# A change to a kernel

A Trainium2 kernel in raw Bass. Each change is traced through the code before it is run; then its result is given, and at the end why.

## The inputs

From the reference program:

~~~python
kernel_name = 'mk_decoder_preln_d2_seqx_r4_00a3cb'
~~~

The reference program's inputs, by name, type and shape:

~~~text
x: float32 [4, 512, 256]
ctx_1024: float32 [4, 1024, 256]
L0_attn_Wq: float32 [256, 256]
L0_attn_bq: float32 [256]
L0_attn_Wk: float32 [256, 256]
L0_attn_bk: float32 [256]
L0_attn_Wv: float32 [256, 256]
L0_attn_bv: float32 [256]
L0_xattn_gamma_media: float32 [256]
L0_xattn_beta_media: float32 [256]
L0_xattn_gamma_lat: float32 [256]
L0_xattn_beta_lat: float32 [256]
L0_xattn_Wq: float32 [256, 1024]
L0_xattn_bq: float32 [1024]
L0_xattn_Wkv: float32 [256, 2048]
L0_xattn_bkv: float32 [2048]
L0_xattn_Wo: float32 [1024, 256]
L0_xattn_bo: float32 [256]
L0_ffn_w1: float32 [1024, 256]
L0_ffn_conv_w: float32 [1024, 1, 3]
L0_ffn_conv_b: float32 [1024]
L0_ffn_w2: float32 [256, 1024]
L1_attn_Wq: float32 [256, 256]
L1_attn_bq: float32 [256]
L1_attn_Wk: float32 [256, 256]
L1_attn_bk: float32 [256]
L1_attn_Wv: float32 [256, 256]
L1_attn_bv: float32 [256]
L1_attn_Wo: float32 [256, 256]
L1_attn_bo: float32 [256]
L1_xattn_Wq: float32 [256, 256]
L1_xattn_bq: float32 [256]
L1_xattn_Wk: float32 [256, 256]
L1_xattn_bk: float32 [256]
L1_xattn_Wv: float32 [256, 256]
L1_xattn_bv: float32 [256]
L1_xattn_Wo: float32 [256, 256]
L1_xattn_bo: float32 [256]
L1_ffn_Wg: float32 [256, 8]
L1_ffn_bg: float32 [8]
L1_ffn_W1: float32 [8, 256, 256]
L1_ffn_b1: float32 [8, 256]
L1_ffn_W2: float32 [8, 256, 256]
L1_ffn_b2: float32 [8, 256]
~~~

## The kernel

This version passes the check below. Parts that the changes do not touch are left out, as marked.

~~~python
import concourse.bass as bass
import numpy as np
from concourse import mybir
from contextlib import ExitStack
F32 = mybir.dt.float32
F16 = mybir.dt.float16
BF16 = mybir.dt.bfloat16
ALU = mybir.AluOpType
ACT = mybir.ActivationFunctionType
AX = mybir.AxisListType
B, S, D = 4, 512, 256
NCTX = 1024
P = 128
NT = S // P
DC = D // P
# ... lines 16 to 21 left out
LH, LD = 16, 16
# ... lines 23 to 27 left out
NE = 8
BL = 64
# ... lines 30 to 59 left out
        self.sem = ctx.enter_context(nc.semaphore(name))
        self.per_batch, self.credit = per_batch, credit
    def at(self, b, n):
        return b * self.per_batch + n + self.credit
class Order:
    def __init__(self, eng, sem):
        self.eng, self.sem, self.n = eng, sem, 0
# ... lines 67 to 69 left out
    def wait(self, lag=0):
# ... lines 71 to 74 left out
def decoder(nc, x_dram, ctx_dram, ctxT_dram, w_dram, moe_in, tern_in, col_in, row_in, b2_in, mask_in,
            rope_q_in, rope_k_in, ident_in, ident16_in, out):
    c_ = ExitStack()
    with c_:
        def sb(name, shape, dt=F32):
            return c_.enter_context(nc.sbuf_tensor(name, shape, dt))
        def sig(name, per_batch=0, credit=0):
            return Signal(nc, c_, name, per_batch, credit)
# ... lines 83 to 87 left out
        yT = tuple(t[:, :, BL:BL + S] for t in y_pad)
# ... lines 89 to 120 left out
        class Layout:
            def __init__(self, at=0):
                self.at = at
            def take(self, shape, dt=F32):
                n = int(np.prod(shape)) * (4 if dt == F32 else 2)
                assert n % 4 == 0 and self.at + n <= ARENA, (self.at, n)
                v = arena[:, self.at // 4:(self.at + n) // 4]
                self.at += n
                if dt != F32:
                    v = v.bitcast(dt)
                names = "abcd"[:len(shape)]
                if len(shape) > 1:
                    v = v.rearrange("p (" + " ".join(names) + ") -> p " + " ".join(names),
                                    **{k: s for k, s in zip(names, shape)})
                return v
            def pair(self, shape):
                return self.take(shape, F16), self.take(shape, F16)
        lay = Layout()
# ... lines 139 to 147 left out
        lay = Layout(14336)
# ... lines 149 to 152 left out
        lay = Layout(30720)
# ... lines 154 to 156 left out
        lay = Layout(51200)
        av = lay.pair([NT + 1, D])
        assert lay.at <= 57344
        lay = Layout(8192)
# ... lines 161 to 167 left out
        lay = Layout(69632)
# ... lines 169 to 171 left out
        lay = Layout()
        xpT[0] = lay.pair([KT_TILES, P])
        assert lay.at <= 8192
        lay = Layout()
        hp = lay.take([3, S + 2])
        conv = lay.take([2, 3, S])
        g = lay.take([NM, S])
        gt = lay.take([2, HID])
        gi = lay.take([2, HID], F16)
        gq = lay.take([NM, S], F16)
        lay = Layout()
# ... lines 183 to 189 stand in the diff
        VW = LD + 1
        v17 = lay.take([NCTX // P, LH, VW])
        o32 = lay.take([2, S])
        raw_last = lay.take([HE])
        assert lay.at <= 57344
        lay = Layout(57344)
        craw = arena[:, lay.at // 4:lay.at // 4 + DC * NCTX].rearrange("p (a b) -> p a b", a=DC)
        pr_ = lay.take([RING, S])
        ks = lay.take([LH // 2, NCTX], F16)
        assert lay.at == 98304
        sh = lay.take([2, 2, P], F16)
        lay = Layout()
# ... lines 202 to 209 left out
        ps = c_.enter_context(nc.psum_tensor("ps", [P, 8, 512], F32))
# ... lines 211 to 222 left out
        sel_mm, k_st, q_st = sig("sel_mm", 32), sig("k_st", LH), sig("q_st", LH)
# ... lines 224 to 226 left out
        c_t, c_aff, c_hi, c_lo = sig("c_t", 4), sig("c_aff", 4), sig("c_hi", 4), sig("c_lo", 4)
# ... lines 228 to 234 left out
        NU = 7 * XH
        NTI = NT * XH
        u_mm, u_hi, u_lo = sig("u_mm", NU), sig("u_hi", NU), sig("u_lo", NU, 1)
# ... lines 238 to 243 left out
        g_scale, g_scaled = sig("g_scale", NT), sig("g_scaled", NT)
        g_t, g_quant, gq_t, gq_done = sig("g_t", NT), sig("g_quant", NT), sig("gq_t", NT), sig("gq_done", NT)
# ... lines 246 to 252 stand in the diff
        sh_in = sig("sh_in", 2 * GROUPS * 64)
        b_mm, b_exp, pv_mm = sig("b_mm", 192), sig("b_exp", 192), sig("pv_mm", 8 * 48)
# ... lines 255 to 258 left out
        e_h, e_gelu, e_split, e_y, e_added = (sig("e_h", 2 * NE), sig("e_gelu", 2 * NE),
                                              sig("e_split", NE, 1), sig("e_y", NE), sig("e_added", NE, 1))
        dve_own = sig("dve_own")
        def W(name, c, n0, n):
            width = next(w_ for k_, _, w_ in RESIDENT if k_ == name)
            at = OFF[name] + c * width + n0
            return wh[:, bass.ds(at, n)], wl[:, bass.ds(at, n)]
        def C(name, i=0):
            return col[:, bass.ds(COL[name] + i, 1)]
        def R(name, n=D):
            return row[:, ROW[name]:ROW[name] + n]
        def both(pair, *at):
            return tuple(t[at] for t in pair)
# ... lines 272 to 278 left out
        FIRST = (0, 1, 4, 5, 3, 2, 6)
        CTX_DST = [both(cT, slice(None), slice(None), slice(512 * k, 512 * k + 512)) for k in range(3)]
# ... lines 281 to 286 stand in the diff
        XO_AT = ((7, 0), (7, 1), (0, 0), (1, 0))
        class Mode:
# ... lines 289 to 315 left out
            def part(self, a):
                g_, r = divmod(a, self.per_group)
                pp, r = divmod(r, NT * self.nch)
# ... lines 319 to 325 stand in the diff
        @block.sync
        def _(sp):
# ... lines 328 to 332 left out
            for k in range(WCH):
                if k == 2:
                    for dst, src in [(col, col_in), (row, row_in), (b2, b2_in), (ident, ident_in), (ident16, ident16_in)]:
                        sp.dma_start(dst[:], src).then_inc(const_in.sem, 16)
# ... lines 337 to 341 left out
            for dst, src in [(rope_q, rope_q_in), (rope_k, rope_k_in)]:
                sp.dma_start(dst[:], src).then_inc(table_in.sem, 16)
            sp.wait_ge(w_lo.sem, WCH + 1)
            sp.wait_ge(t_done.sem, 2)
            def transpose_hi(b, n, s_, later):
# ... lines 347 to 349 left out
                sp.dma_start_transpose(xpT[s_][0], xq[s_][0]).then_inc(th_in[s_].sem, 16)
            def transpose_lo(b, n, s_):
                sp.wait_ge(s_lo.sem, s_lo.at(b, n + 1))
                sp.dma_start_transpose(xpT[s_][1], xq[s_][1]).then_inc(tl_in[s_].sem, 16)
            for b in range(B):
# ... lines 355 to 384 left out
                sp.wait_ge(e_added.sem, e_added.at(b, NE))
# ... lines 386 to 388 left out
        def _(pool):
            nc.gpsimd.memset(ones, 1.0).then_inc(pads_set.sem, 1)
            for t in (*y_pad, *akT_pad):
                nc.gpsimd.memset(t[:, :, 0:BL], 0.0).then_inc(pads_set.sem, 1)
                nc.gpsimd.memset(t[:, :, BL + S:], 0.0).then_inc(pads_set.sem, 1)
            nc.gpsimd.memset(sel[:], 0.0).then_inc(pads_set.sem, 1)
# ... lines 395 to 404 stand in the diff
                for c in range(DC):
                    nc.gpsimd.tensor_copy(crT[0][:, c, :], craw[:, c, :]).then_inc(cr_hi.sem, 1)
                for c in range(DC):
                    pool.wait_ge(cr_hi.sem, cr_hi.at(b, c + 1))
                    nc.gpsimd.tensor_tensor(crT[1][:, c, :], craw[:, c, :], crT[0][:, c, :], ALU.subtract).then_inc(cr_lo.sem, 1)
            def split_experts(b):
                pool.wait_ge(raw_in.sem, raw_in.at(b, 32))
                for k in range(2 * NE):
# ... lines 413 to 416 left out
                    nc.gpsimd.tensor_tensor(ew[:, k, 1, :], raw[k], ew[:, k, 0, :], ALU.subtract).then_inc(ew_lo.sem, 1)
# ... lines 418 to 429 left out
            context_rstd(0)
            next_rstd(0)
# ... lines 432 to 438 stand in the diff
                        pool.wait_ge(var_ready.sem, var_ready.at(b, NORM_AT[k] + part + 1))
                        nc.gpsimd.tensor_tensor(rstd[:, at], ve[:, at], col[:, COL["half"]:COL["half"] + n], ALU.pow)\
                          .then_inc(rstd_ready.sem, 1)
# ... lines 442 to 449 stand in the diff
                if b < B - 1:
# ... lines 451 to 454 left out
        def _(pe):
            mm = nc.tensor.matmul
            def product(out_, pairs):
                last, n = None, len(pairs)
                for k, ((lh, ll), (rh, rl_)) in enumerate(pairs):
                    mm(out_, lh, rh, start=(k == 0), stop=False)
                    mm(out_, lh, rl_, start=False, stop=False)
                    last = mm(out_, ll, rh, start=False, stop=(k == n - 1))
                return last
            def first_product(b, k, out_, pairs, y_left, hi_=y_hi, lo_=y_lo):
                for c, ((lh, ll), (rh, rl_)) in enumerate(pairs):
                    pe.wait_ge(hi_.sem, hi_.at(b, 2 * k + c + 1))
                    mm(out_, lh, rh, start=(c == 0), stop=False)
                    mm(out_, lh if y_left else ll, rl_ if y_left else rh, start=False, stop=False)
                for c, ((lh, ll), (rh, rl_)) in enumerate(pairs):
                    pe.wait_ge(lo_.sem, lo_.at(b, 2 * k + c + 1))
                    last = mm(out_, ll if y_left else lh, rh if y_left else rl_, start=False, stop=(c == DC - 1))
                return last
            def keep_warm(n, bank):
                for _ in range(n):
                    mm(ps[:, bank, :], ident16[:], wh[:, 0:512], start=True, stop=True)
            def transpose_y(b, k, at=(0, 1)):
                for i in range(NT):
                    pe.wait_ge(y_ready.sem, y_ready.at(b, Y_FIRST[k] + i + 1))
                    for c in range(DC):
                        last = nc.tensor.transpose(ps[:, at[c], P * i:P * i + P], y[:, i, P * c:P * c + P], ident[:])
                        if i == NT - 1:
                            last.then_inc(y_t.sem, 1)
# ... lines 483 to 505 left out
            mm(ps[:, 0, 0:2], ones, wsum[:], start=True, stop=True).then_inc(t_all.sem, 1)
            def window_keys(t, js):
                for j in js:
                    name, m = ("aq", "ak")[j // 2], j % 2
                    d_, pairs = ps[:, (Q_BANK + K_BANK)[j], :], [(W(name, c, P * m, P), both(yT, slice(None), c)) for c in range(DC)]
# ... lines 511 to 569 left out
            def project(h, tiles):
                for i in tiles:
                    (oh, ol), (wh_, wl_) = both(oT, slice(None), h, slice(P * i, P * i + P)), W("xo", h, 0, D)
                    bank, half = XO_AT[i]
                    d_ = ps[:, bank, D * half:D * half + D]
# ... lines 575 to 655 left out
            def bitnet(b):
# ... lines 657 to 687 left out
                for j in range(NT + 1):
                    if j < NT:
# ... lines 690 to 692 left out
                        dst = ps[:, j % 2, :].bitcast(F16)
# ... lines 694 to 731 left out
            def turned_scores(b, mode, t, j):
                n, g_, kt = 4 * t + j, t // mode.nkt, t % mode.nkt
                pp, e = divmod(j, 2)
                if t + j == 0:
                    pe.wait_ge(k_st.sem, k_st.at(b, LH // 2 * (mode.m + 1)))
                    pe.wait_ge(q_st.sem, q_st.at(b, LH // 2 * (mode.m + 1)))
# ... lines 738 to 765 left out
            def self_product(b, j):
                name, m = ("sk", "sq")[j % 2], j // 2
                pairs = [(W(name, c, P * m, P), both(yT, slice(None), c)) for c in range(DC)]
                last = product(ps[:, 4 + j, :], pairs) if j else first_product(b, 2, ps[:, 4, :], pairs, False)
                last.then_inc(lq_mm.sem, 1)
            def self_value(b, i):
                if i == 0:
                    pe.wait_ge(lq_lo.sem, lq_lo.at(b, 2 * DC))
                last = product(ps[:, 6 + i // 2, D * (i % 2):D * (i % 2) + D],
                               [(both(yT, slice(None), c, slice(P * i, P * i + P)), W("sv", c, 0, D)) for c in range(DC)])
                if i % 2:
                    last.then_inc(lv_mm.sem, 1)
# ... lines 778 to 783 stand in the diff
                    last.then_inc(lv_mm.sem, 1)
            def select(d_, src, kinds, p_, t0):
                c, jj = divmod(p_, 4)
                for part in range(2):
                    last = mm(d_, sel[:, kinds + part, jj, :], src[part][:, c, t0:t0 + 512], start=(part == 0), stop=(part == 1))
# ... lines 789 to 811 stand in the diff
                    self_product(b, 3)
                elif a in SELF_SELECT:
                    select_k(b, 0, SELF_SELECT.index(a) + 1)
                    select_q(b, 0, SELF_SELECT.index(a) + 1)
# ... lines 816 to 822 stand in the diff
                    cross_value(b, CROSS_VALUE.index(a))
            def attend(b, m_):
                mode = MODES[m_]
                for a in range(mode.upto(0)):
                    slots(b, mode, a, a + 1)
                    (between_self, between_cross)[m_](b, a)
                for t in range(mode.steps):
                    for half in range(2):
                        for j in range(2):
                            turned_scores(b, mode, t, 2 * half + j)
                        slots(b, mode, mode.upto(2 * t + half), mode.upto(2 * t + half + 1))
                        if 2 * t + half == mode.last_shift:
                            shift_slot(b, mode, GROUPS - 1)
                        if mode.output_after(2 * t + half) is not None:
                            output_slot(b, mode, mode.output_after(2 * t + half))
                        if t >= 2:
                            weigh(b, mode, t - 2, half)
                    if t == mode.steps - 2:
                        pe.wait_ge(sl_free.sem, sl_free.at(b, mode.slot0 + mode.n_slots))
                        transpose_chunk(0, 0)
# ... lines 843 to 856 stand in the diff
                    last = product(d_, pairs) if i else first_product(b, 3 + 2 * m_, d_, pairs, True)
                    last.then_inc(lx_mm.sem, 1)
            def self_attention(b):
                pe.wait_ge(var_ready.sem, var_ready.at(b, NORM_AT[2] + 1))
                keep_warm(4, 4)
                transpose_y(b, 2)
                keep_warm(6, 4)
                self_product(b, 0)
                self_product(b, 1)
                select_k(b, 0, 0)
# ... lines 867 to 890 stand in the diff
                for m in range(DC):
                    last = product(ps[:, 2 * par + m, :],
                                   [(tuple(ewc[:, bass.ds(2 * e * EW + HE * part + D * c + P * m, P)] for part in range(2)),
                                     both(zT, slice(None), c)) for c in range(DC)])
                    last.then_inc(e_h.sem, 1)
            def expert_out(b, e, par):
                pe.wait_ge(e_split.sem, e_split.at(b, e + 1))
                if e < NE - 1:
                    pe.wait_ge(e_added.sem, e_added.at(b, e))
# ... lines 900 to 905 left out
            def routed(b):
# ... lines 907 to 912 left out
                for i in range(NT):
                    d_, pairs = ps[:, 2, NE * i:NE * i + NE], [(both(zT, slice(None), c, slice(P * i, P * i + P)),
# ... lines 915 to 927 left out
                for i in range(NT):
                    d_ = ps[:, 4 + i // 2, D * (i % 2):D * (i % 2) + D]
# ... lines 930 to 960 left out
        def _(act):
            A = nc.scalar.activation
            for k in range(WCH):
                act.wait_ge(w_in[k].sem, 16)
                A(wh[:, WC * k:WC * k + WC], stage[:, k, :], ACT.Copy).then_inc(w_hi.sem, 1)
            act.wait_ge(const_in.sem, 16 * 5)
            A(b2h[:], b2[:], ACT.Copy).then_inc(b2_hi.sem, 1)
# ... lines 968 to 1065 left out
            def latent(b):
# ... lines 1067 to 1069 left out
                A(CTX_DST[2][0][:, 1, :], ps[:, LAT_AT[1], :], ACT.Identity, bias=C("bl", 1), scale=C("gl", 1)).then_inc(y_hi.sem, 1)
                act.wait_ge(aff_done.sem, aff_done.at(b, 1))
                A(CTX_DST[2][0][:, 0, :], aff[:, 0, :], ACT.Copy).then_inc(y_hi.sem, 1)
# ... lines 1073 to 1083 left out
            def bitnet(b):
                load_table(1, ACT.Silu)
                split_hi(b, 1, yT)
                def silu(m):
                    act.wait_ge(h_conv.sem, h_conv.at(b, m + 1))
                    A(g[:, m, :], conv[:, m % 2, 2, :], ACT.Silu).then_inc(h_silu.sem, 1)
                for m in range(NM):
# ... lines 1091 to 1093 left out
                    A(hp[:, m % 3, 1:1 + S], ps[:, 2 + m % 2, :], ACT.Copy, scale=mw[:, 0:1]).then_inc(h_pad.sem, 1)
# ... lines 1095 to 1114 left out
            def attend(b, m_):
                mode = MODES[m_]
                if m_ == 0:
                    act.wait_ge(cr_lo.sem, cr_lo.at(b, DC))
                def copy_output(g_):
                    act.wait_ge(pv_mm.sem, pv_mm.at(b, 8 * (mode.step0 + (g_ + 1) * mode.nkt)))
                    A(o32[:, g_ % 2, :], ps[:, 7, :], ACT.Copy).then_inc(o_copied.sem, 1)
                for n in range(mode.tiles):
                    g_, past = divmod(n - 4 * 2, 4 * mode.nkt)
                    if g_ >= 1 and past == 0:
                        copy_output(g_ - 1)
                    act.wait_ge(b_mm.sem, b_mm.at(b, mode.tile0 + n + 1))
                    if n >= RING:
                        act.wait_ge(pv_mm.sem, pv_mm.at(b, 8 * (mode.step0 + (n - RING) // 4 + 1)))
                    A(pr_[:, n % RING, :], ps[:, 4 + n % 3, :], ACT.Exp).then_inc(b_exp.sem, 1)
# ... lines 1130 to 1143 stand in the diff
                A((dk[0][:, c, 0:S], dq[0][:, c, :])[j % 2], ps[:, 4 + j, :], ACT.Identity, bias=C(("sbk", "sbq")[j % 2], c))\
                    .then_inc(lq_hi.sem, 1)
            def stacked_k(b, m_, p_):
                act.wait_ge(sel_mm.sem, sel_mm.at(b, LH * m_ + 2 * p_ + 1))
                n = (S, NCTX)[m_]
                A(ks[:, p_, 0:n], banks(4, 1 + m_), ACT.Identity, bias=k_pad[:]).then_inc(k_st.sem, 1)
            def stacked_q(b, m_, p_):
                act.wait_ge(sel_mm.sem, sel_mm.at(b, LH * m_ + 2 * p_ + 2))
                A(qs[:, p_, :], ps[:, 5 + m_, :], ACT.Copy, scale=(LD ** -0.5, 1.0)[m_]).then_inc(q_st.sem, 1)
            def self_attention(b):
# ... lines 1154 to 1165 left out
                        values_hi(b, 0, 0, 6)
                values_hi(b, 1, 1, 7)
# ... lines 1168 to 1177 stand in the diff
                    stacked_k(b, 1, p_)
                    stacked_q(b, 1, p_)
                values_hi(b, 5, 3, 7)
                attend(b, 1)
            def routed(b):
# ... lines 1183 to 1189 left out
                A(mT[0:NE, :], ps[0:NE, 3, :], ACT.Copy).then_inc(r_mT.sem, 1)
                for e in range(NE):
                    if e == 5 and b < B - 1:
                        next_hi(b + 1)
                    act.wait_ge(e_split.sem, e_split.at(b, 2 * (e // 2)))
                    for m in range(DC):
                        act.wait_ge(e_h.sem, e_h.at(b, 2 * e + m + 1))
                        A(hg[:, e % 2, m, :], ps[:, 2 * (e % 2) + m, :], ACT.Gelu, bias=C("b1", e * DC + m)).then_inc(e_gelu.sem, 1)
# ... lines 1198 to 1206 left out
        @block.vector
        def _(dve):
# ... lines 1209 to 1215 stand in the diff
                at = slice(WC * k, WC * k + WC)
                TT(wl[:, at], stage[:, k, :], wh[:, at], ALU.subtract).then_inc(w_lo.sem, 1)
            def ternary(k):
                own.link(TS_(tstage[k], tstage[k], msc[:, k:k + 1], ROUND, ALU.mult, ALU.add))
                own.link(TS_(tstage[k], tstage[k], ROUND, -1.0, ALU.subtract, ALU.max))
                TS_(tern[:, k, :], tstage[k], 1.0, None, ALU.min).then_inc(t_done.sem, 1)
            dve.wait_ge(t_in.sem, 32)
            for k in range(2):
                V.tensor_reduce(wsum[:, k:k + 1], tstage[k], AX.X, ALU.add, apply_absolute_value=True).then_inc(t_sum.sem, 1)
# ... lines 1225 to 1233 left out
            def moments(b, k, src, first=0, twice=False):
# ... lines 1235 to 1240 left out
                if twice:
                    TS_(ve[:], mv[:, :, 1], 1.0 + 1e-5, 1e-10, ALU.mult, ALU.add).then_inc(var_ready.sem, 1)
                else:
                    TS_(ve[:], mv[:, :, 1], 1e-5, None, ALU.add).then_inc(var_ready.sem, 1)
            def normalise(b, k, src, dst):
                dve.wait_ge(rstd_ready.sem, rstd_ready.at(b, NORM_AT[k] + 1))
                for i in range(NT):
                    TS_(dst[:, i, :], src[:, i, :], mv[:, i, 0:1], rstd[:, i:i + 1], ALU.subtract, ALU.mult).then_inc(y_ready.sem, 1)
# ... lines 1249 to 1251 left out
            def context_moments(t):
# ... lines 1253 to 1259 left out
                TS_(c_ve[:], c_mv[:, :, 1], 1e-5, None, ALU.add).then_inc(c_var.sem, 1)
# ... lines 1261 to 1266 left out
            def context_lo(t, half):
                for n in range(2 * half, 2 * half + 2):
                    dve.wait_ge(c_hi.sem, c_hi.at(t, n + 1))
                    TT(CTX_DST[half][1][:, n % 2, :], caff[:, n, :], CTX_DST[half][0][:, n % 2, :], ALU.subtract).then_inc(c_lo.sem, 1)
# ... lines 1271 to 1274 left out
            def next_moments(t):
# ... lines 1276 to 1279 left out
                TS_(ve[:], mv[:, :, 1], 1e-5, None, ALU.add).then_inc(n_var.sem, 1)
            def next_rows(t):
                dve.wait_ge(n_rs.sem, n_rs.at(t, 1))
                for i in range(NT):
                    TS_(y[:, i, :], y[:, i, :], mv[:, i, 0:1], rstd[:, i:i + 1], ALU.subtract, ALU.mult).then_inc(n_ready.sem, 1)
            def next_lo(t):
# ... lines 1286 to 1293 stand in the diff
                    else:
                        ins = TT(dst[1][:, c, :], ps[:, c, :], dst[0][:, c, :], ALU.subtract)
                    ins.then_inc(y_lo.sem, 1)
            def add_rows(bias):
                own.link(TT(x[:], x[:], rows4(R(bias)), ALU.add))
            def unit_lo(b, h, par, k, n, bank=7):
# ... lines 1300 to 1309 left out
                ins.then_inc(u_lo.sem, 1)
            def window_lo(t):
                for j in range(2):
                    dve.wait_ge(a_proj.sem, a_proj.at(t, j + 1))
                    TS_(aff[:, j, :], ps[:, Q_BANK[j], :], C("abq", j), float(D) ** -0.5, ALU.add, ALU.mult).then_inc(a_q.sem, 1)
# ... lines 1315 to 1322 left out
            def window_value_lo(b, j):
                dve.wait_ge(av_hi.sem, av_hi.at(b, j + 1))
                if j < 2:
                    TT(av[1][:, 2 * j:2 * j + 2, :].rearrange("p a n -> p (a n)"), ps[:, 4 + j, :],
                       av[0][:, 2 * j:2 * j + 2, :].rearrange("p a n -> p (a n)"), ALU.subtract).then_inc(av_lo.sem, 1)
                else:
                    TT(av[1][:, NT, :], ps[:, 1, 0:D], av[0][:, NT, :], ALU.subtract).then_inc(av_lo.sem, 1)
            def windowed(b):
# ... lines 1331 to 1340 left out
                for half in range(2):
                    dve.wait_ge(a_pthi.sem, a_pthi.at(b, half + 1))
                    at = slice(4 * half, 4 * half + 4)
                    TT(a_pT[1][:, at, :].rearrange("p a n -> p (a n)"), ps[:, 2 + half, :],
                       a_pT[0][:, at, :].rearrange("p a n -> p (a n)"), ALU.subtract).then_inc(a_ptlo.sem, 1)
# ... lines 1346 to 1359 left out
            def maxes(b, n, i):
                dve.wait_ge(s_mm.sem, s_mm.at(b, n + 1))
                s_ = banks(3 * (i % 2), 3)
                TS_(s_, s_, -XS, None, ALU.mult, ALU.min, accum_out=nm[:, i:i + 1]).then_inc(s_max.sem, 1)
            def scale_of(b, n, i):
                dve.wait_ge(s_exp.sem, s_exp.at(b, n + 1))
                own.link(V.reciprocal(rs[:, i:i + 1], sums[:, i:i + 1]))
                TS_(rs[:, i:i + 1], rs[:, i:i + 1], PSC, None, ALU.mult).then_inc(s_rs.sem, 1)
            def scaled_lo(b, n, i, turn=None):
# ... lines 1369 to 1371 left out
                STT(xq[i % 2][1], xp[:, i % 2, :], rs[:, i:i + 1], xq[i % 2][0], ALU.mult, ALU.subtract).then_inc(s_lo.sem, 1)
# ... lines 1373 to 1412 left out
            def latent(b):
# ... lines 1414 to 1439 left out
                for k in range(2):
                    dve.wait_ge(xo_mm.sem, xo_mm.at(b, k + 1))
                    src = ps[:, 0:2, 0:D] if k else ps[:, 7, :].rearrange("p (a n) -> p a n", a=2)
# ... lines 1443 to 1474 left out
            def bitnet(b):
# ... lines 1476 to 1493 left out
                def tap(m, k):
                    src, dst = hp[:, m % 3, k:k + S], conv[:, m % 2, k, :]
# ... lines 1496 to 1528 left out
                def add_tile(j, iv):
                    dve.wait_ge(f_mm.sem, f_mm.at(b, j + 1))
                    STT(x[:, j, :], ps[:, 2 + j % 2, 0:D], iv, x[:, j, :], ALU.mult, ALU.add).then_inc(f_added.sem, 1)
# ... lines 1532 to 1543 left out
            def max_slot(b, mode, a):
# ... lines 1545 to 1549 left out
                if mode.nch == 2 and (a + 1) % mode.per_group == 0:
                    dve.wait_ge(sl_free.sem, sl_free.at(b, mode.slot0 + z + 1))
                    both_ch = nmx[:, g_ % 2].rearrange("p k e c i -> p k (e c i)")
                    TT(both_ch[:, 0], both_ch[:, 0], both_ch[:, 1], ALU.min).then_inc(nm_done.sem, 1)
            def shift_split(b, mode, g_):
# ... lines 1555 to 1558 left out
                src = ps[0:16, 2 * (z % 2), 0:P]
# ... lines 1560 to 1567 left out
            def outputs(b, mode, g_):
# ... lines 1569 to 1572 left out
                o = ps[:, 2 * (z % 2), :].rearrange("p (i j d) -> p i j d", i=NT, j=LH // GROUPS)
                own.link(V.reciprocal(rl[:], o[:, :, :, LD]))
                d0 = D // GROUPS * g_
# ... lines 1576 to 1611 stand in the diff
                        shift_split(b, mode, GROUPS - 1)
                    if mode.output_after(2 * t) is not None:
                        outputs(b, mode, mode.output_after(2 * t))
                    slots(b, mode, mode.upto(2 * t + 1), mode.upto(2 * t + 2))
                    if 2 * t + 1 == mode.last_shift:
                        shift_split(b, mode, GROUPS - 1)
                    if m_ == 1 and b < B - 1 and t == mode.last_shift // 2:
# ... lines 1619 to 1628 stand in the diff
                        TT(x[:, i, :], ps[:, TILE_BANK[i], 0:D], x[:, i, :], ALU.add).then_inc(lx_added.sem, 1)
                    if i >= 1:
                        dve.wait_ge(lx_added.sem, lx_added.at(b, NT * m_ + i))
                        stats(x, i - 1)
            def self_lo(b, j):
                dve.wait_ge(lq_hi.sem, lq_hi.at(b, j + 1))
                c = j // 2
                hi, lo = (t[:, c, 0:S] for t in (dk, dq)[j % 2])
                STT(lo, ps[:, 4 + j, :], C(("sbk", "sbq")[j % 2], c), hi, ALU.add, ALU.subtract).then_inc(lq_lo.sem, 1)
            def first_q(b, m_):
                dve.wait_ge(sel_mm.sem, sel_mm.at(b, LH * m_ + 2))
                TS_(qs[:, 0, :], ps[:, 5 + m_, :], (LD ** -0.5, 1.0)[m_], None, ALU.mult).then_inc(q_st.sem, 1)
            def self_attention(b):
                norm(b, 2, x, y, NT)
                split_lo(b, 2, yT)
                V.memset(v17[:, :, :, LD:VW], 1.0).then_inc(ones_set.sem, 1)
                self_lo(b, 0)
                self_lo(b, 1)
                first_q(b, 0)
# ... lines 1648 to 1668 stand in the diff
                own.link(V.tensor_copy(hgT[par][0], hg[:, par, :, :]))
                TT(hgT[par][1], hg[:, par, :, :], hgT[par][0], ALU.subtract).then_inc(e_split.sem, 1)
            def add_expert(b, e, par):
                dve.wait_ge(e_y.sem, e_y.at(b, e + 1))
                for i in range(NT):
                    last = STT(x[:, i, :], ps[:, OUT_BANK[e] + i // 2, D * (i % 2):D * (i % 2) + D],
                               lg[:, 4, i, bass.ds(e, 1)], x[:, i, :], ALU.mult, ALU.add)
                last.then_inc(e_added.sem, 1)
                dve.wait_ge(e_added.sem, e_added.at(b, e + 1))
# ... lines 1678 to 1717 left out
            src = ident16[:].rearrange("p (j e d) -> p j e d", j=4, e=2)
            for kind, r_ in ((0, 0), (0, 1), (1, 2), (2, 0), (2, 2), (3, 1)):
                dst = sel[:, kind].rearrange("p j (e n) -> p j e n", e=2)[:, :, :, LD * r_:LD * r_ + LD]
                TS_(dst, src, 1.0, None, ALU.mult).then_inc(sel_set.sem, 1)
# ... lines 1722 to 1725 left out
            TT(b2l[:], b2[:], b2h[:], ALU.subtract).then_inc(w_lo.sem, 1)
# ... lines 1727 to 1751 left out
    for p_ in range(4):
# ... lines 1753 to 1763 left out
def kernel(**inputs):
# ... lines 1765 to 1769 left out
    names_t = dict(sq="L1_attn_Wq", sk="L1_attn_Wk", sv="L1_attn_Wv", so="L1_attn_Wo", cq="L1_xattn_Wq",
                   ck="L1_xattn_Wk", cv="L1_xattn_Wv", co="L1_xattn_Wo")
# ... lines 1772 to 1778 left out
    cbq, cbk = i["L1_xattn_bq"], i["L1_xattn_bk"]
# ... lines 1780 to 1802 left out
~~~

## The check

Each version is built for the chip and then run in the instruction-level simulator with its race detector on. The run must end, and the outputs must be finite and agree with the reference within bounds. A version can fail by a data race, a semaphore race, a deadlock, NaN or inf, wrong values, a read of memory that it has not written, or a refusal by the build. The simulator fills memory that was never written with NaN and refuses most reads of bytes that still belong to an earlier tile.

## Change 1, to the kernel above

~~~diff
--- before.py
+++ after.py
@@ -183,7 +183,7 @@
         crT = lay.pair([DC, NCTX])
         dq = lay.pair([DC, S])
         dk = lay.pair([DC, NCTX])
-        rt = lay.take([2, 2, S])
+        rt = lay.take([3, 2, S])
         assert lay.at <= 32768
         lay = Layout(32768)
         qs = lay.take([LH // 2, S], F16)
@@ -246,7 +246,8 @@
         f_mm, f_added = sig("f_mm", NT), sig("f_added", NT)
         lq_mm, lq_hi, lq_lo = sig("lq_mm", 4), sig("lq_hi", 4), sig("lq_lo", 4)
         cr_hi, cr_lo = sig("cr_hi", DC), sig("cr_lo", DC)
-        rp_mm, rp_mul, rp_sum, rp_hi, rp_lo = sig("rp_mm", 6), sig("rp_mul", 6), sig("rp_sum", 6), sig("rp_hi", 6), sig("rp_lo", 6, 1)
+        rp_mm, rp_mul, rp_sum, rp_hi, rp_lo = sig("rp_mm", 12), sig("rp_mul", 12), sig("rp_sum", 5), sig("rp_hi", 5), sig("rp_lo", 5)
+        rq_sum, rq_hi, rq_lo = sig("rq_sum", 1), sig("rq_hi", 1), sig("rq_lo", 1)
         lv_mm, lv_hi = sig("lv_mm", 6), sig("lv_hi", 6)
         ones_set = sig("ones_set", 1)
         sl_mm, sl_free, nm_done = sig("sl_mm", 2 * 112), sig("sl_free", 110), sig("nm_done", GROUPS)
@@ -281,6 +282,16 @@
         FIRST_BANK = (0, 1, 0, 1, 3, 2, 6)
         Q_BANK, K_BANK = (1, 0), (2, 3)
         TILE_BANK = (2, 3, 0, 1)
+        RP_PARTS = ((0, 0), (0, 1), (1, 0), (1, 1), (2, 0), (4, 0), (4, 1), (2, 1), (3, 0), (5, 0), (5, 1), (3, 1))
+        RP_BANK = dict(zip(RP_PARTS, (4, 5, 6, 7, 4, 5, 6, 7, 2, 7, 7, 7)))
+        RP_ROOM = (0, 1, 0, 1, 2, 0)
+        RP_POOL = (0, 1, 2, 5, 3)
+        def rp_upto(j, s_):
+            return RP_PARTS.index((j, s_)) + 1
+        def rp_source(j):
+            return j - 4 if j >= 4 else j // 2
+        def rp_dest(j, part):
+            return dq[part][:, j - 4, :] if j >= 4 else dk[part][:, j // 2, 512 * (j % 2):512 * (j % 2) + 512]
         XS = float(np.float32(XD ** -0.5))
         PSC = 1024.0
         OUT_BANK = (4,) * (NE - 1) + (6,)
@@ -319,7 +330,7 @@
                 i, ch = divmod(r, self.nch)
                 return g_, pp, i, ch
         SELF_SELECT, SELF_VALUE = (2, 4, 6, 7, 8, 9, 10), (3, 5, 11, 12)
-        CROSS_SELECT, CROSS_VALUE = (3, 7, 11, 12, 14, 15, 16), (1, 2, 5, 6, 9, 10, 18, 19)
+        CROSS_SELECT, CROSS_VALUE = (3, 7, 11, 12, 14, 15, 16), (4, 5, 6, 8, 9, 10, 18, 19)
         MODES = [Mode(0, 1, 0, 0, 0), Mode(1, 2, 39, 40, 64)]
         assert [m.n_slots for m in MODES] == [39, 71]
         block = c_.enter_context(nc.Block())
@@ -395,10 +406,16 @@
             pool.wait_ge(const_in.sem, 16 * 5)
             pool.wait_ge(mask_in_s.sem, 16)
             nc.gpsimd.tensor_copy(mask[:], mask_raw).then_inc(mask_set.sem, 1)
-            def add_rotated(b, j):
-                pool.wait_ge(rp_mul.sem, rp_mul.at(b, j + 1))
-                nc.gpsimd.tensor_tensor(rt[:, j % 2, 0, :], rt[:, j % 2, 0, :], rt[:, j % 2, 1, :], ALU.add)\
-                  .then_inc(rp_sum.sem, 1)
+            def rotated(b, j):
+                n, r_ = RP_POOL.index(j), rt[:, RP_ROOM[j]]
+                pool.wait_ge(rp_mul.sem, rp_mul.at(b, rp_upto(j, 1)))
+                nc.gpsimd.tensor_tensor(r_[:, 0, :], r_[:, 0, :], r_[:, 1, :], ALU.add).then_inc(rp_sum.sem, 1)
+                if j == 0:
+                    pool.wait_ge(sel_mm.sem, sel_mm.at(b, LH))
+                pool.wait_ge(rp_sum.sem, rp_sum.at(b, n + 1))
+                nc.gpsimd.tensor_copy(rp_dest(j, 0), r_[:, 0, :]).then_inc(rp_hi.sem, 1)
+                pool.wait_ge(rp_hi.sem, rp_hi.at(b, n + 1))
+                nc.gpsimd.tensor_tensor(rp_dest(j, 1), r_[:, 0, :], rp_dest(j, 0), ALU.subtract).then_inc(rp_lo.sem, 1)
             def split_context(b):
                 pool.wait_ge(craw_in.sem, craw_in.at(b, 16))
                 pool.wait_ge(sl_free.sem, sl_free.at(b, 1))
@@ -432,7 +449,7 @@
             for b in range(B):
                 for k in range(5):
                     if k == 3:
-                        add_rotated(b, 0)
+                        rotated(b, 0)
                     n = NT // NORM_PARTS[k]
                     for part in range(NORM_PARTS[k]):
                         at = slice(n * part, n * part + n)
@@ -442,8 +459,8 @@
                     if k == 2:
                         split_context(b)
                     if k == 3:
-                        for j in range(1, 4):
-                            add_rotated(b, j)
+                        for j in RP_POOL[1:]:
+                            rotated(b, j)
                         split_experts(b)
                         if b < B - 1:
                             context_rstd(b + 1)
@@ -778,6 +795,8 @@
             def cross_value(b, i):
                 if i % 2 == 0 and i:
                     pe.wait_ge(lv_hi.sem, lv_hi.at(b, 2 + i // 2))
+                elif i == 0:
+                    pe.wait_ge(rp_mul.sem, rp_mul.at(b, 12))
                 last = product(ps[:, 7, D * (i % 2):D * (i % 2) + D],
                                [(both(crT, slice(None), c, slice(P * i, P * i + P)), W("cv", c, 0, D)) for c in range(DC)])
                 if i % 2:
@@ -789,23 +808,23 @@
                 return last
             def select_k(b, m_, p_):
                 if p_ % 4 == 0:
-                    split, n = ((lq_lo, 2 * (p_ // 4) + 1), (rp_lo, 2 * (p_ // 4) + 2))[m_]
+                    split, n = ((lq_lo, 2 * (p_ // 4) + 1), (rp_lo, (2, 5)[p_ // 4]))[m_]
                     pe.wait_ge(split.sem, split.at(b, n))
                 if p_:
                     pe.wait_ge(k_st.sem, k_st.at(b, LH // 2 * m_ + p_))
                 elif m_:
-                    pe.wait_ge(rp_mul.sem, rp_mul.at(b, 5))
+                    pe.wait_ge(rp_mul.sem, rp_mul.at(b, rp_upto(4, 0)))
                 for ch in range(1 + m_):
                     last = select(ps[:, 4 + ch, :], dk, 0, p_, 512 * ch)
                 last.then_inc(sel_mm.sem, 1)
             def select_q(b, m_, p_):
                 if p_ % 4 == 0:
-                    split, n = ((lq_lo, 2 * (p_ // 4) + 2), (rp_lo, 5 + p_ // 4))[m_]
+                    split, n = ((lq_lo, 2 * (p_ // 4) + 2), ((rq_lo, 1), (rp_lo, 4))[p_ // 4])[m_]
                     pe.wait_ge(split.sem, split.at(b, n))
                 if p_:
                     pe.wait_ge(q_st.sem, q_st.at(b, LH // 2 * m_ + p_))
                 elif m_:
-                    pe.wait_ge(rp_mul.sem, rp_mul.at(b, 6))
+                    pe.wait_ge(rp_mul.sem, rp_mul.at(b, rp_upto(4, 1)))
                 select(ps[:, 5 + m_, :], dq, 2, p_, 0).then_inc(sel_mm.sem, 1)
             def between_self(b, a):
                 if a == 1:
@@ -816,7 +835,11 @@
                 elif a in SELF_VALUE:
                     self_value(b, SELF_VALUE.index(a))
             def between_cross(b, a):
-                if a in CROSS_SELECT:
+                if a < 3:
+                    if a == 0:
+                        pe.wait_ge(rp_mul.sem, rp_mul.at(b, rp_upto(3, 0)))
+                    rope_part(b, *((5, 0), (5, 1), (3, 1))[a])
+                elif a in CROSS_SELECT:
                     select_k(b, 1, CROSS_SELECT.index(a) + 1)
                     select_q(b, 1, CROSS_SELECT.index(a) + 1)
                 elif a in CROSS_VALUE:
@@ -843,14 +866,17 @@
                 for t in range(mode.steps - 2, mode.steps):
                     for half in range(2):
                         weigh(b, mode, t, half)
+                if m_ == 0:
+                    pe.wait_ge(cr_lo.sem, cr_lo.at(b, DC))
+                    rope_part(b, 0, 0, 0, 4)
                 output_slot(b, mode, GROUPS - 1)
                 if m_ == 0:
-                    pe.wait_ge(cr_lo.sem, cr_lo.at(b, DC))
-                    rope_product(b, 0)
+                    rope_part(b, 0, 0, 4, 2)
+                    rope_part(b, 0, 1, 0, 2)
                 pe.wait_ge(y_ready.sem, y_ready.at(b, Y_FIRST[3 + 2 * m_] + 1))
                 transpose_chunk(1, 1)
                 if m_ == 0:
-                    rope_product(b, 1)
+                    rope_part(b, 0, 1, 2, 4)
                 for i in range(NT):
                     d_, pairs = ps[:, TILE_BANK[i], 0:D], [(both(yT, slice(None), c, slice(P * i, P * i + P)),
                                                             W(("so", "co")[m_], c, 0, D)) for c in range(DC)]
@@ -867,24 +893,37 @@
                 self_product(b, 2)
                 select_q(b, 0, 0)
                 attend(b, 0)
-            def rope_product(b, j):
-                if j >= 2:
-                    pe.wait_ge(rp_mul.sem, rp_mul.at(b, j - 1))
-                m = j - 4 if j >= 4 else j // 2
-                t0 = 512 * (j % 2)
-                src = [both(yT, slice(None), c) if j >= 4 else both(crT, slice(None), c, slice(t0, t0 + 512)) for c in range(DC)]
-                for s_, name in enumerate((("cq", "cqs") if j >= 4 else ("ck", "cks"))):
-                    d_, pairs = ps[:, 4 + 2 * (j % 2) + s_, :], [(W(name, c, P * m, P), src[c]) for c in range(DC)]
-                    last = first_product(b, 4, d_, pairs, False) if j == 4 and s_ == 0 else product(d_, pairs)
-                last.then_inc(rp_mm.sem, 1)
+            def rope_part(b, j, s_, first=0, n=3 * DC):
+                at = RP_PARTS.index((j, s_))
+                bank, m = RP_BANK[j, s_], rp_source(j)
+                if first == 0:
+                    held = max((k + 1 for k in range(at) if RP_BANK[RP_PARTS[k]] == bank), default=0)
+                    if held:
+                        pe.wait_ge(rp_mul.sem, rp_mul.at(b, held))
+                name = (("ck", "cks"), ("cq", "cqs"))[j // 4][s_]
+                src = [both(yT, slice(None), c) if j >= 4 else both(crT, slice(None), c, slice(512 * (j % 2), 512 * (j % 2) + 512))
+                       for c in range(DC)]
+                pairs = [(W(name, c, P * m, P), src[c]) for c in range(DC)]
+                if (j, s_) == (4, 0):
+                    last = first_product(b, 4, ps[:, bank, :], pairs, False)
+                else:
+                    for k in range(first, first + n):
+                        (lh, ll), (rh, rl_) = pairs[k // 3]
+                        last = mm(ps[:, bank, :], ll if k % 3 == 2 else lh, rl_ if k % 3 == 1 else rh,
+                                  start=(k == 0), stop=(k == 3 * DC - 1))
+                if first + n == 3 * DC:
+                    last.then_inc(rp_mm.sem, 1)
             def cross_attention(b):
-                for j in range(2, 6):
-                    if j == 4:
-                        transpose_y(b, 4)
-                        keep_warm(8, 2)
-                    rope_product(b, j)
+                rope_part(b, 1, 0)
+                rope_part(b, 1, 1)
+                rope_part(b, 2, 0, 0, 3)
+                transpose_y(b, 4)
+                rope_part(b, 2, 0, 3, 3)
+                for j, s_ in ((4, 0), (4, 1), (2, 1)):
+                    rope_part(b, j, s_)
+                select_k(b, 1, 0)
                 pe.wait_ge(lx_added.sem, lx_added.at(b, NT))
-                select_k(b, 1, 0)
+                rope_part(b, 3, 0)
                 select_q(b, 1, 0)
                 attend(b, 1)
             def expert_hidden(b, e, par):
@@ -1130,14 +1169,9 @@
                 split_hi(b, 3 + 2 * m_, yT, bias=("sbv", "cbv")[m_], only=(0,))
                 copy_output(GROUPS - 1)
                 split_hi(b, 3 + 2 * m_, yT, bias=("sbv", "cbv")[m_], only=(1,))
-                if m_ == 0:
-                    for j in range(2):
-                        rotated_hi(b, j)
-            def rotated_hi(b, j):
-                act.wait_ge(rp_sum.sem, rp_sum.at(b, j + 1))
-                t0 = 512 * (j % 2)
-                dst = dq[0][:, j - 4, :] if j >= 4 else dk[0][:, j // 2, t0:t0 + 512]
-                A(dst, rt[:, j % 2, 0, :], ACT.Copy).then_inc(rp_hi.sem, 1)
+            def first_q_hi(b):
+                act.wait_ge(rq_sum.sem, rq_sum.at(b, 1))
+                A(dq[0][:, 0, :], rt[:, RP_ROOM[4], 0, :], ACT.Copy).then_inc(rq_hi.sem, 1)
             def self_hi(b, j):
                 act.wait_ge(lq_mm.sem, lq_mm.at(b, j + 1))
                 c = j // 2
@@ -1168,10 +1202,8 @@
                 attend(b, 0)
             def cross_attention(b):
                 split_hi(b, 4, yT)
-                for j in range(2, 5):
-                    rotated_hi(b, j)
+                first_q_hi(b)
                 stacked_k(b, 1, 0)
-                rotated_hi(b, 5)
                 for p_ in range(1, 8):
                     if p_ < 4:
                         values_hi(b, 1 + p_, p_ - 1, 7)
@@ -1209,7 +1241,7 @@
             V = nc.vector
             own = Order(dve, dve_own.sem)
             TT, TS_, STT = V.tensor_tensor, V.tensor_scalar, V.scalar_tensor_tensor
-            for signal in (u_lo, e_added, e_split, rp_lo):
+            for signal in (u_lo, e_added, e_split):
                 dve.sem_inc(signal.sem, 1)
             def weights_lo(k):
                 dve.wait_ge(w_hi.sem, k + 1)
@@ -1286,8 +1318,8 @@
                 for c in range(DC):
                     dve.wait_ge(n_hi.sem, n_hi.at(t, c + 1))
                     TT(yT[1][:, c, :], ps[:, 6 + c, :], yT[0][:, c, :], ALU.subtract).then_inc(n_lo.sem, 1)
-            def split_lo(b, k, dst, bias=None):
-                for c in range(DC):
+            def split_lo(b, k, dst, bias=None, only=range(DC)):
+                for c in only:
                     dve.wait_ge(y_hi.sem, y_hi.at(b, 2 * k + c + 1))
                     if bias:
                         ins = STT(dst[1][:, c, :], ps[:, c, :], C(bias, c), dst[0][:, c, :], ALU.add, ALU.subtract)
@@ -1576,36 +1608,31 @@
                 TT(y[:, :, d0:d0 + D // GROUPS].rearrange("p i (j d) -> p i j d", d=LD), o[:, :, :, 0:LD],
                    rl[:].unsqueeze(3).to_broadcast([P, NT, LH // GROUPS, LD]), ALU.mult)\
                     .then_inc((sl_free if g_ < GROUPS - 1 else y_ready).sem, 1)
-            def rotate(b, j):
-                dve.wait_ge(rp_mm.sem, rp_mm.at(b, j + 1))
-                if j >= 2:
-                    dve.wait_ge(rp_lo.sem, rp_lo.at(b, j - 1))
-                m = j - 4 if j >= 4 else j // 2
-                t0 = 512 * (j % 2)
+            def rotate(b, j, s_):
+                n = rp_upto(j, s_)
+                dve.wait_ge(rp_mm.sem, rp_mm.at(b, n))
+                if s_ == 0 and j in (2, 3, 5):
+                    dve.wait_ge(rp_lo.sem, rp_lo.at(b, {2: 1, 3: 2, 5: 3}[j]))
+                m, t0 = rp_source(j), 512 * (j % 2)
                 tab = rope_q if j >= 4 else rope_k[:, :, t0:t0 + 512]
-                names = ("cbq", "cbqs") if j >= 4 else ("cbk", "cbks")
-                r_ = rt[:, j % 2]
-                for s_ in range(2):
-                    last = STT(r_[:, s_, :], ps[:, 4 + 2 * (j % 2) + s_, :], C(names[s_], m), tab[:, s_, :], ALU.add, ALU.mult)
-                last.then_inc(rp_mul.sem, 1)
-            def rotate_sum(b, j):
-                r_ = rt[:, j % 2]
-                dve.wait_ge(rp_mul.sem, rp_mul.at(b, j + 1))
-                dve.wait_ge(rp_sum.sem, rp_sum.at(b, j))
-                TT(r_[:, 0, :], r_[:, 0, :], r_[:, 1, :], ALU.add).then_inc(rp_sum.sem, 1)
-            def rotated_lo(b, j):
-                dve.wait_ge(rp_hi.sem, rp_hi.at(b, j + 1))
-                t0 = 512 * (j % 2)
-                hi, lo = (t[:, j - 4, :] if j >= 4 else t[:, j // 2, t0:t0 + 512] for t in (dq if j >= 4 else dk))
-                TT(lo, rt[:, j % 2, 0, :], hi, ALU.subtract).then_inc(rp_lo.sem, 1)
+                name = (("cbk", "cbks"), ("cbq", "cbqs"))[j // 4][s_]
+                STT(rt[:, RP_ROOM[j], s_, :], ps[:, RP_BANK[j, s_], :], C(name, m), tab[:, s_, :], ALU.add, ALU.mult)\
+                    .then_inc(rp_mul.sem, 1)
+            def first_q_sum(b):
+                r_ = rt[:, RP_ROOM[4]]
+                dve.wait_ge(rp_mul.sem, rp_mul.at(b, rp_upto(4, 1)))
+                TT(r_[:, 0, :], r_[:, 0, :], r_[:, 1, :], ALU.add).then_inc(rq_sum.sem, 1)
+            def first_q_lo(b):
+                dve.wait_ge(rq_hi.sem, rq_hi.at(b, 1))
+                TT(dq[1][:, 0, :], rt[:, RP_ROOM[4], 0, :], dq[0][:, 0, :], ALU.subtract).then_inc(rq_lo.sem, 1)
             def attend(b, m_):
                 mode = MODES[m_]
                 for a in range(mode.upto(0)):
                     slots(b, mode, a, a + 1)
                     if m_ == 0 and a < 2:
                         self_lo(b, 2 + a)
-                    elif m_ == 1 and a == 0:
-                        rotated_lo(b, 5)
+                    elif m_ == 1 and a < 3:
+                        rotate(b, *((5, 0), (5, 1), (3, 1))[a])
                 for t in range(mode.steps):
                     slots(b, mode, mode.upto(2 * t), mode.upto(2 * t + 1))
                     if 2 * t == mode.last_shift:
@@ -1619,10 +1646,14 @@
                         context_moments(b + 1)
                         context_rows(b + 1)
                 add_rows(("sbo", "cbo")[m_])
+                bias = ("sbv", "cbv")[m_]
+                split_lo(b, 3 + 2 * m_, yT, bias=bias, only=(0,))
                 outputs(b, mode, GROUPS - 1)
-                split_lo(b, 3 + 2 * m_, yT, bias=("sbv", "cbv")[m_])
                 if m_ == 0:
-                    rotate(b, 0)
+                    rotate(b, 0, 0)
+                split_lo(b, 3 + 2 * m_, yT, bias=bias, only=(1,))
+                if m_ == 0:
+                    rotate(b, 0, 1)
                 for i in range(NT + 1):
                     if i < NT:
                         dve.wait_ge(lx_mm.sem, lx_mm.at(b, NT * m_ + i + 1))
@@ -1648,21 +1679,19 @@
                 attend(b, 0)
             def cross_attention(b):
                 moments(b, 3, x, NT)
-                rotate(b, 1)
-                rotated_lo(b, 0)
+                rotate(b, 1, 0)
                 normalise(b, 3, x, y)
-                rotated_lo(b, 1)
-                rotate(b, 2)
+                rotate(b, 1, 1)
                 split_lo(b, 4, yT)
-                rotate(b, 3)
-                rotated_lo(b, 2)
-                rotate(b, 4)
-                rotate_sum(b, 4)
-                rotated_lo(b, 3)
-                rotate(b, 5)
-                rotated_lo(b, 4)
-                rotate_sum(b, 5)
+                rotate(b, 2, 0)
+                rotate(b, 4, 0)
+                rotate(b, 4, 1)
+                first_q_sum(b)
+                rotate(b, 2, 1)
+                first_q_lo(b)
                 first_q(b, 1)
+                rotate(b, 3, 0)
+                attend(b, 1)
                 attend(b, 1)
             def split_hidden(b, e, par):
                 dve.wait_ge(e_gelu.sem, e_gelu.at(b, 2 * e + 2))
~~~

### Trace

1. The diff, in order:
- `rt` grows from `[2, 2, S]` to `[3, 2, S]`.
- `rp_mm` and `rp_mul` count 12 per batch; `rp_sum`, `rp_hi`, `rp_lo` count 5; `rq_sum`, `rq_hi`, `rq_lo` are new.
- Tables `RP_PARTS`, `RP_BANK`, `RP_ROOM`, `RP_POOL` are added; `CROSS_VALUE` moves.
- Pool: `rotated` sums and splits jobs 0, 1, 2, 5, 3.
- PE: `cross_value`, `select_k`, `select_q` get new waits; `between_cross` issues rope parts at a = 0, 1, 2; `attend` and `cross_attention` issue `rope_part`.
- ACT: `first_q_hi` replaces `rotated_hi`.
- DVE: the `rp_lo` credit goes; `split_lo` takes `only`; `rotate` works by part; `first_q_sum` and `first_q_lo` are new; `attend` and `cross_attention` are reordered, and the end of `cross_attention` gains lines.

2. Space. From `Layout()` at 0: `crT` is 2*(2*1024*2) = 8192 bytes, `dq` 2*(2*512*2) = 4096, `dk` 8192, `rt` 3*2*512*4 = 12288. The sum is 32768, and `assert lay.at <= 32768` holds exactly.

3. Part order. PE issues (0,0), (0,1) in `attend(b, 0)`, then (1,0), (1,1), (2,0), (4,0), (4,1), (2,1), (3,0), then (5,0), (5,1), (3,1) in `between_cross`. This is `RP_PARTS`. DVE calls `rotate` in the same order, the last three at a = 0, 1, 2. Index n of `rp_mm` and `rp_mul` therefore means the same part on both sides.

4. Banks. (2,0) reuses bank 4 after (0,0): held = 1. (4,0) reuses 5: held = 2. (4,1) reuses 6: held = 3. (2,1) reuses 7: held = 4. `select_k` into 4 and 5 waits for `rp_upto(4, 0)` = 6, which covers (2,0) at 5 also. `select_q` into bank 6 waits for 7. `cross_value` in bank 7 waits for 12. (3,0) in bank 2 follows `lx_added.at(b, NT)`, and at a = 0 PE waits for `rp_upto(3, 0)` = 9. These close on printed lines.

5. Rooms and a possible cycle. Rooms are 0, 1, 0, 1, 2, 0 for j = 0..5. `rotate(2,0)` waits for `rp_lo` 1, (3,0) for 2, (5,0) for 3, which are Pool's jobs 0, 1, 2. Could Pool hold back the rstd DVE wants? `rotated(b, 0)` needs `rp_mul` 2, and DVE produces part (0,1) before its residual adds; its `sel_mm` wait for LH is met during self attention. Job 1 comes after rstd k=3, and `rotate(1,1)` comes after `normalise`, so there is no cycle. `select_k` 0 needs `rp_lo` 2 (jobs 0, 1); p_ = 4 needs 5; `select_q` 0 needs `rq_lo` 1, p_ = 4 needs `rp_lo` 4 (job 5). All sources precede their waits.

6. The end of DVE's `cross_attention`. The new text reads `first_q(b, 1)`, `+ rotate(b, 3, 0)`, `+ attend(b, 1)`, then the unchanged `attend(b, 1)`. Is this a replaced line misread? The hunk header says 21 old and 19 new lines: 12 are removed and 10 added, which counts the added `attend` among the ten. DVE thus runs `attend(b, 1)` twice in each batch, while PE's `cross_attention` and ACT's call it once each.

7. The second pass by hand, b = 0. The waits in it, `own`'s apart, are absolute counts within the batch. `rotate(5,0)` waits for `rp_mm` 10 and `rp_lo` 3, both already reached, and raises `rp_mul` to 13, past its 12 per batch. Its write to `rt` room 0 falls after Pool's read, since PE's `select_q` at p_ = 4 waited for that split before the scores DVE already consumed. That access alone is closed; the surplus count is not.

8. The second pass through the slots. `max_slot` waits cannot hold, because all scores were reported in the first pass. When a group is full, `dve.wait_ge(sl_free.sem, sl_free.at(b, mode.slot0 + z + 1))` precedes `TT(both_ch[:, 0], both_ch[:, 0], both_ch[:, 1], ALU.min)`. In the first pass this count meant that the reductions just issued had landed. Now `sl_free` is already past it, so the wait passes at once and the `TT` reads what preceding DVE instructions write. The inside of `max_slot` is left out, so the tail supplies a case whose lines in `attend` are all printed.

9. The tail. Second-pass `TT(x[:, i, :], ps[:, TILE_BANK[i], 0:D], x[:, i, :], ALU.add)` increments `lx_added`, and `dve.wait_ge(lx_added.sem, lx_added.at(b, NT * m_ + i))` guards `stats(x, i - 1)`. For i = 1 that is count 5 of the batch; the first pass already took it to 8. The guard no longer orders the read of `x[:, 0, :]` after the new write. The Trainium skill's VectorE page says the DRAIN does not make a same-engine read-after-write safe without a semaphore. The kernel's own waits serve this need, so the pair is unordered: a data race.

10. Wider effect. After batch 0, `sl_free`, `rp_mul`, `nm_done`, `y_ready` and `lx_added` run ahead. In batch 1, PE waits such as `pe.wait_ge(rp_mul.sem, rp_mul.at(b, held))` with `at` = 12 + 1 are met by surplus counts (15 already), so PE may overwrite banks that DVE still reads. This is also unordered PSUM access.

11. Other outcomes. Does the doubled call hang? Its waits are thresholds already reached, or `own` counts that its own instructions raise, and extra increments cannot hold back a `wait_ge`, so a deadlock is not indicated. Values would be wrong too: `add_rows` adds `cbo` twice and the projection is added to `x` twice. A semaphore race is less direct, as the surplus increments come from DVE in its queue order. No printed operand is illegal for its engine.

12. Weighing. The rope rearrangement balances. The duplicated DVE `attend(b, 1)` is certain in batch 0, and its guards are stale before any output could be compared. With the race detector on, unordered accesses in the second pass, or PSUM overlap in batch 1, should be reported ahead of wrong values. The forecast is a data race, with wrong values next.

Verdict before the run: it fails with a data race (chance of passing: 3 in 100).

### Result

The version failed with a data race.

~~~text
PsumBankConflict: PSUM bank conflict (core 0): DVE READ(ps) and the earlier PE WRITE(ps) both use PSUM bank 7, partitions 0-31, and nothing orders them: the earlier instruction is PE instruction #3793 and engine DVE is only synchronized with PE instructions through #3777.
Prior Instruction I-5961 :  PE Matmult out=[dt.float32@ps_set+3968:[[4096, 128], [1, 128]]] in=[dt.float32@ident_set:[[128, 128], [1, 128]], dt.float32@arena_set+22400:[[24832, 128], [1, 128]]] start_tensor_calc=True stop_tensor_calc=True is_transpose=True tile_size=(128, 128) tile_position=(0, 0)  update:S[c_t]++1
Current Instruction I-26704 : DVE TensorScalarPtr wait:S[rp_lo]>=3 out=[dt.float32@arena_set+5120:[[24832, 128], [1, 512]]] in=[dt.float32@ps_set+3584:[[4096, 128], [1, 512]], dt.float32@col_set+75:[[105, 128], [1, 1]], dt.float32@rope_q_set:[[1024, 128], [1, 512]]] op0=AluOpType.add reverse0=False op1=AluOpType.mult reverse1=False apply_transpose=False is_tensor_scalar_addr=False is_scalar_tensor_tensor=True is_tensor_tensor_scan=False negate_second_output=False  update:S[rp_mul]++1
~~~

## Trying a fix

Step 6 found it: DVE's doubled `attend(b, 1)`. `rp_lo>=3`, `rope_q` and `ps`+3584 identify step 7's repeated `rotate(5,0)`; its stale waits order DVE only through PE #3777, while #3793's `c_t` transpose already fills bank 7. The added call must go.

~~~diff
--- before.py
+++ after.py
@@ -1693,5 +1693,4 @@
                 rotate(b, 3, 0)
                 attend(b, 1)
-                attend(b, 1)
             def split_hidden(b, e, par):
                 dve.wait_ge(e_gelu.sem, e_gelu.at(b, 2 * e + 2))
~~~

With one call, DVE adds 12 to `rp_mul` per batch, as its count says, and reads bank 7 before `cross_value` and later transposes, which follow the wait for 12. Steps 3 to 5 on part order, banks and rooms then apply. The remaining risk is a second fault the early stop hid, likely in left-out lines: the arena bytes that the larger `rt` takes, or the moved value slots. Passing is the likelier outcome. Chance of passing: 88 in 100.

The patched version passed the check.

With the surplus call gone, the patched version passed, so the rope change raises no fault in the check as it stands; it was not run on a chip. The patch cures the fault and gives up no overlap and no part of the rope change. The risk that the forecast placed in left-out lines did not show. The sentence before the patch credits the stale waits with too much: the repeated wait on `rp_mm` orders DVE only after the matmuls of part (5,0), and #3777 is as far as all of DVE's waits up to that point had taken it.

## Why change 1 failed

The deciding rule is in the message: two engines may not use one PSUM bank and the same partitions without an order between them. A `wait_ge` orders its engine only after the increments that it counts, so the repeated wait for `rp_mm` 10 gives no order with a PE write issued after them. Before the change, DVE rotated each part once in a batch, each time after the `rp_mm` count of its own matmuls.

On a chip the overlap would be a fault too: the Trainium skill's PSUM page says a TensorE write meeting a VectorE read in one bank and quadrant raises an error and mostly returns wrong data.

The trace in hindsight. The forecast was right, and by the right cause. Step 6 decided it, counting 12 removed and 10 added lines to show the second call was real. Step 7 met the very instruction reported but tested only its `rt` write, and that only against Pool's read, and left its read of bank 7 untested. Step 12's "unordered accesses in the second pass" covers the report; the PSUM overlap that it named was in batch 1, and the reported one is in batch 0. Step 8 rested on the left-out inside of `max_slot`. The races of steps 8 to 10 are not confirmed by this message, though the patched version lacks the repeated pass they all need. Step 9 also left out that the page it cites found one intervening DVE op to remove the stale read, and the `TT` of tile 1 stands between the write of tile 0 and `stats(x, 0)`. Step 11 took for granted that the banks of `TILE_BANK` still held the projection in the second pass, which no printed line shows. The pass supports steps 2 to 5: the rope rearrangement, its space, banks and order of waits raised no fault in that run.

To carry over. When a rewritten block ends in a call that also stands as an unchanged line below it, count the calls per engine. Where its `wait_ge` counts are absolute within the batch, a repeated pass meets them already reached, so each read and write in it, in PSUM or SBUF, needs testing against what the other engines do next with the same memory.
